# A change to a kernel

A Trainium2 kernel in raw Bass. Each change is traced through the code before it is run; then its result is given, and at the end why.

## The inputs

From the reference program:

~~~python
kernel_name = 'mk_xattn_ffn_d1_seqx_r4_2ed512'
~~~

The reference program's inputs, by name, type and shape:

~~~text
x: float32 [128, 128, 256]
ctx_1024: float32 [128, 128, 256]
L0_xattn_Wq: float32 [256, 256]
L0_xattn_Wk: float32 [256, 256]
L0_xattn_Wv: float32 [256, 256]
L0_xattn_Wo: float32 [256, 256]
L0_ffn_shared_up: float32 [2, 128, 256]
L0_ffn_shared_down: float32 [2, 256, 128]
L0_ffn_routed_up: float32 [16, 128, 256]
L0_ffn_routed_down: float32 [16, 256, 128]
L0_ffn_router_w: float32 [16, 256]
~~~

## The kernel

This version passes the check below. Parts that the changes do not touch are left out, as marked.

~~~python
import concourse.bass as bass
from concourse import mybir
from contextlib import ExitStack
F32 = mybir.dt.float32
F32R = mybir.dt.float32r
BF16 = mybir.dt.bfloat16
I32 = mybir.dt.int32
ALU = mybir.AluOpType
ACT = mybir.ActivationFunctionType
AX = mybir.AxisListType
P = 128
B, S, E = 128, 128, 256
KC = E // P
NH, HD = 16, 16
GT = 4
G = B // GT
T = GT * P
NSH, NRT, TOPK, EH = 2, 16, 4, 128
NX = NSH + NRT
HW = 2 * HD
SCALE = 1.0 / HD ** 0.5
EPS = 1e-5
RT = 512
NT = (B * S * TOPK + NRT * (RT - 1)) // RT
SETS = -(-NT // 4)
SET = 4 * RT
NU = NT + G
W = E + 2 * NRT
AHEAD = 6
ATT_BANKS = {"S": [0, 1, 2, 3], "K0": [4], "K1": [6], "Q0": [4], "Q1": [6], "VA": [4], "VB": [6], "PV": [5], "OTR": [7],
             "MT": [5], "OT": [7], "XT": [1, 2], "XT2": [1, 2], "RL": [1], "RK": [1], "OP": [0], "ST": [4, 5, 6, 7]}
FFN_BANKS = {"TR": lambda u: [0, 1], "U": lambda r: [2 + r % 2], "DN": lambda u: [4 + 2 * (u % 2), 5 + 2 * (u % 2)]}
def attention_steps():
    out = [("LN1", 0), ("NA1", 0), ("XT", 0), ("K0", 0), ("K1", 0), ("Q0", 0), ("Q1", 0), ("VA", 0), ("VB", 0), ("VA", 1), ("VB", 1),
           ("LN1", 1), ("NA1", 1), ("XT", 1), ("S", 0), ("MT", 0), ("ST", 0)]
    for n in range(B):
        g, i = divmod(n, GT)
        first, second, third, after = {
            0: (("K0", g + 1), ("K1", g + 1), ("RK", g - 2), [("R2", g - 2)]),
            1: (("Q0", g + 1), ("Q1", g + 1), ("XT2", g - 1), [("LN1", g + 2)]),
            2: (("VA", 2 * g + 2), ("VB", 2 * g + 2), ("RL", g - 1), []),
            3: (("VA", 2 * g + 3), ("VB", 2 * g + 3), ("XT", g + 2), [("LN2", g), ("R1", g - 1), ("WS", g)])}[i]
        s = TOPK * (n - 2 * GT - 1)
        out += [("S", n + 1), ("SC", s), first, ("PV", n), ("SC", s + 1)]
        if i == 2:
            out.append(("NA1", g + 2))
        out += [second, ("OTR", n)]
        if i == 0:
            out.append(("NA2", g - 1))
        out += [("SC", s + 2), third, ("OT", n), ("SC", s + 3), ("MT", n + 1), ("OP", n), ("ST", n + 1)]
        out += after
    g = G
    out += [("RK", g - 2), ("R2", g - 2), ("NA2", g - 1), ("XT2", g - 1), ("RL", g - 1), ("R1", g - 1), ("RK", g - 1), ("R2", g - 1)]
    out += [("SC", k) for k in range(TOPK * (B - 2 * GT - 1), TOPK * B)]
    last = {"SC": TOPK * B, "S": B, "MT": B, "ST": B, "VA": 2 * G, "VB": 2 * G}
    return [(name, n) for name, n in out if 0 <= n < last.get(name, B if name in ("PV", "OTR", "OT", "OP") else G)]
def ffn_units():
    out = [("S", g) for g in range(AHEAD)]
    rest = G - AHEAD
    g = AHEAD
    for t in range(NT):
        out.append(("R", t))
        while g < G and (g - AHEAD + 1) * NT <= (t + 1) * (rest + 1):
            out.append(("S", g))
            g += 1
    return out
UNITS = ffn_units()
UPS = [(u, k) for u, (kind, _) in enumerate(UNITS) for k in range(1 if kind == "R" else NSH)]
BLOCK = {n: u for u, (kind, n) in enumerate(UNITS) if kind == "R"}
def ffn_steps():
    out, up = [], 0
    for u in range(-2, NU + 1):
        if 0 <= u < NU:
            while up < len(UPS) and UPS[up][0] == u:
                out.append(("U", up))
                up += 1
        if u + 2 < NU:
            kind, n = UNITS[u + 2]
            out.append(("TR", u + 2))
            if kind == "R":
                out.append(("PAY", n))
        if 0 < u:
            out.append(("DN", u - 1))
        if u + 2 < NU and UNITS[u + 2][0] == "R":
            out.append(("WC", UNITS[u + 2][1]))
    return out
ATT = attention_steps()
FFN = ffn_steps()
def ordinals():
    count, seen = [0] * 8, {}
    for steps, banks in ((ATT, lambda name, n: ATT_BANKS.get(name, [])),
                         (FFN, lambda name, n: FFN_BANKS[name](n) if name in FFN_BANKS else [])):
        for name, n in steps:
            for b in banks(name, n):
                count[b] += 1
                seen[b, name, n] = count[b]
    return seen
NTH = ordinals()
def program(nc, x, ctx_t, wq, wk, wv, wo, wall_in, rw, out):
    es = ExitStack()
    with es:
        def sem(name):
            return es.enter_context(nc.semaphore(name))
        def sb(name, shape, dt=F32):
            return es.enter_context(nc.sbuf_tensor(name, shape, dt))
        xs = nc.dram_tensor("xs", (SETS * SET, W), F32).ap()
        yt = nc.dram_tensor("yt", (B * S * TOPK + SET, E), F32).ap()
        x2d = nc.dram_tensor("x2d", (B * S, E), F32).ap()
        yd = nc.dram_tensor("yd", (B * S, E), F32).ap()
        td = nc.dram_tensor("td", (P, 2), I32).ap()
# ... lines 111 to 121 left out
        top = sb("top", [P, GT, 8])
        rest = sb("rest", [P, GT, NRT + TOPK])
        gm = [sb(f"gm{k}", [P, GT + 1, NRT], BF16) for k in range(2)]
        key = sb("key", [P, GT, NRT])
        pk = sb("pk", [P, GT, 8])
        ones = sb("ones", [P, GT * NRT], BF16)
# ... lines 128 to 139 left out
        wall = routed.enter_context(nc.sbuf_tensor("wall", [P, NRT, 2, 2, E], F32R))
        early = ExitStack()
        def sa(name, shape, dt=F32):
            return early.enter_context(nc.sbuf_tensor(name, shape, dt))
# ... lines 144 to 151 left out
        xn = sa("xn", [P, GT, E])
        xt = sa("xt", [P, KC, T])
        km = [sa(f"km{k}", [P, KC, GT, 2, P]) for k in range(2)]
        qt = [sa(f"qt{k}", [P, KC, T]) for k in range(2)]
        vp = [sa(f"vp{k}", [P, GT, NH, HW]) for k in range(2)]
        pr = sa("pr", [P, NH, P])
        mb = sa("mb", [P, NH], BF16)
        ms = [sa(f"ms{k}", [P, 4, 32]) for k in range(2)]
        mt = [sa(f"mt{k}", [P, P], BF16) for k in range(2)]
        osb = sa("osb", [P, 4, P])
        rd = sa("rd", [P, NH])
        o = sa("o", [P, NH, HD])
        ot = sa("ot", [P, KC, P])
        stage = [sa(f"stage{k}", [P, 1, 2, E]) for k in range(2)]
        st1, mv1, ve1, rs1 = sa("st1", [P, GT, 6]), sa("mv1", [P, GT, 2]), sa("ve1", [P, GT]), sa("rs1", [P, GT])
        ng1, nb1, ng2, nb2 = (sa(k, [P, GT]) for k in ("ng1", "nb1", "ng2", "nb2"))
        st2, mv2, ve2, rs2 = sa("st2", [P, GT, 6]), sa("mv2", [P, GT, 2]), sa("ve2", [P, GT]), sa("rs2", [P, GT])
        early.close()
        late = ExitStack()
        def sc(name, shape, dt=F32):
            return late.enter_context(nc.sbuf_tensor(name, shape, dt))
        xr = [sc(f"xr{k}", [P, GT, W]) for k in range(3)]
        wt = [sc(f"wt{k}", [P, 2, 2, E], F32R) for k in range(3)]
        xh = [sc(f"xh{k}", [P, KC, T], F32R) for k in range(2)]
        xl = [sc(f"xl{k}", [P, KC, T], F32R) for k in range(2)]
        xf = [sc(f"xf{k}", [P, KC, T]) for k in range(2)]
        act = sc("act", [P, 2, NSH, T])
        hh = sc("hh", [P, 4, T], F32R)
        hl = sc("hl", [P, 4, T], F32R)
        yo = [sc(f"yo{k}", [P, GT, E]) for k in range(4)]
        yr = [sc(f"yr{k}", [P, GT, E]) for k in range(2)]
        gt = sc("gt", [P, 8, GT])
        ix = sc("ix", [P, 8, GT], I32)
        late.close()
        routed.close()
        gb = [es.enter_context(nc.sbuf_tensor(f"gb{k}", [P, GT, TOPK, E], F32)) for k in range(4)]
        rr = [es.enter_context(nc.sbuf_tensor(f"rr{k}", [P, GT, E], F32)) for k in range(4)]
        banks = [es.enter_context(nc.psum_tensor(f"A{b}", [P, 512], F32)) for b in range(8)]
        w_in, ctx_in, x_in = sem("w_in"), [sem(f"ctx_in{k}") for k in range(2)], [sem(f"x_in{k}") for k in range(2)]
        const_pool, const_dve, const_set, pool_set = sem("const_pool"), sem("const_dve"), sem("const_set"), sem("pool_set")
        fill = [sem(f"fill{b}") for b in range(8)]
        drain = [sem(f"drain{b}") for b in range(8)]
        ln1_st, ln1_mv, ln1_ve, ln1_rs, xn_ready = sem("ln1_st"), sem("ln1_mv"), sem("ln1_ve"), sem("ln1_rs"), sem("xn_ready")
        ln1_pw, ln2_pw = sem("ln1_pw"), sem("ln2_pw")
        m_hi, m_lo = sem("m_hi"), sem("m_lo")
        rd_ready, y_ready = sem("rd_ready"), sem("y_ready")
        ln2_st, ln2_mv, ln2_ve, ln2_rs, xn2_ready = sem("ln2_st"), sem("ln2_mv"), sem("ln2_ve"), sem("ln2_rs"), sem("xn2_ready")
        y_kept, x2_kept = [sem(f"y_kept{k}") for k in range(4)], [sem(f"x2_kept{k}") for k in range(4)]
        r_max, r1, r_exp, r_mask, r2, rows_set = sem("r_max"), sem("r1"), sem("r_exp"), sem("r_mask"), sem("r2"), sem("rows_set")
        sent = [sem(f"sent{k}") for k in range(4)]
        stage_in, stage_hi, stage_done = [sem(f"stage_in{k}") for k in range(2)], sem("stage_hi"), sem("stage_done")
        table, table_iota, table_set, table_out, table_in = sem("table"), sem("table_iota"), sem("table_set"), sem("table_out"), sem("table_in")
        xr_in = [sem(f"xr_in{k}") for k in range(3)]
        blank_set, emptied = sem("blank_set"), [sem(f"emptied{k}") for k in range(4)]
        wc, x_hi, paid = sem("wc"), sem("x_hi"), sem("paid")
        gelu, h_hi = sem("gelu"), sem("h_hi")
        yr_in, yr_kept = [sem(f"yr_in{k}") for k in range(2)], [sem(f"yr_kept{k}") for k in range(2)]
        put = [sem(f"put{k}") for k in range(4)]
        gb_in, rr_in = [sem(f"gb_in{k}") for k in range(4)], [sem(f"rr_in{k}") for k in range(4)]
        add_done, added, stored = sem("add_done"), sem("added"), [sem(f"stored{k}") for k in range(4)]
        block = es.enter_context(nc.Block())
        def wait(eng, s, v):
            if v > 0:
                eng.wait_ge(s, v)
        def wait_filled(eng, b, stg, n):
            eng.wait_ge(fill[b], NTH[b, stg, n])
        def wait_drained(eng, b, stg, n):
            eng.wait_ge(drain[b], NTH[b, stg, n])
        def wait_free(eng, b, stg, n):
            wait(eng, drain[b], NTH[b, stg, n] - 1)
        def run(steps, parts):
            for name, n in steps:
                if name in parts:
                    parts[name](n)
        def block_rows(table_, off):
            return table_[bass.ds(off, RT), :].rearrange("(p q) e -> p q e", q=GT)
        def token_rows(table_, g):
            return table_[g * T:(g + 1) * T, :].rearrange("(i s) e -> s i e", i=GT)
        @block.sync
        def _(sp):
            def load_x(g):
                sp.dma_start(xb[g % 4][:, :, :], x[g * GT:(g + 1) * GT, :, :].rearrange("b s e -> s b e"))\
                    .then_inc(x_in[g % 2], 16)
            def load_ctx(g):
                sp.dma_start(cg[g % 2][:, :, :], ctx_t[:, g * T:(g + 1) * T].rearrange("(c p) t -> p c t", p=P))\
                    .then_inc(ctx_in[g % 2], 16)
            def LN1(g):
                if g < 2:
                    return
                wait(sp, y_kept[g % 4], 16 * (g // 4))
                load_x(g)
            def VB(n):
                g, k = divmod(n, 2)
                if k == 1 and g + 2 < G:
                    wait_filled(sp, 6, "VB", n)
                    load_ctx(g + 2)
            def LN2(g):
                sp.wait_ge(y_ready, GT * (g + 1))
                sp.dma_start(token_rows(yd, g), xb[g % 4][:, :, :]).then_inc(y_kept[g % 4], 16)
                sp.wait_ge(xn2_ready, GT * (g + 1))
                sp.dma_start(token_rows(x2d, g), x2[g % 4][:, :, 0:E]).then_inc(x2_kept[g % 4], 16)
                if g + 5 < SETS:
                    make_empty(g + 5)
            def WS(g):
                if g + 2 < NRT:
                    sp.wait_ge(stage_done, g + 1)
                    load_weights(g + 2)
            def make_empty(k):
                rows = xs[k * SET:(k + 1) * SET, :].rearrange("(p r) w -> p r w", p=P)
                sp.dma_start(rows[:, :, 0:E], empty[:, :].unsqueeze(1).broadcast_to([P, 4 * GT, E])).then_inc(emptied[k % 4], 16)
                sp.dma_start(rows[:, :, E:W], blank[:, :, :]).then_inc(emptied[k % 4], 16)
            def load_weights(r):
                sp.dma_start(stage[r % 2][:, :, :, :], wall_in[:, NSH + r:NSH + r + 1, :, :]).then_inc(stage_in[r % 2], 16)
# ... lines 265 to 275 left out
            for k in range(5):
                make_empty(k)
            run(ATT, {"LN1": LN1, "VB": VB, "LN2": LN2, "WS": WS})
            def load_y(g):
                sp.dma_start(yr[g % 2][:, :, :], token_rows(yd, g)).then_inc(yr_in[g % 2], 16)
            def load_unit(u):
                kind, n = UNITS[u]
                if kind == "R":
                    if n == 0:
                        for k in range(4):
                            sp.wait_ge(sent[k], 16 * TOPK * B // 4)
                    sp.dma_start(xr[u % 3][:, :, :], block_rows(xs, n * RT)).then_inc(xr_in[u % 3], 16)
                else:
                    sp.dma_start(xr[u % 3][:, :, 0:E], token_rows(x2d, n)).then_inc(xr_in[u % 3], 16)
                    if n < 2:
                        load_y(n)
            for k in range(4):
                sp.wait_ge(y_kept[k], 16 * (G // 4))
                sp.wait_ge(x2_kept[k], 16 * (G // 4))
            for u in range(3):
                load_unit(u)
            sp.wait_ge(table_set, 1)
            sp.dma_start(td, tab[:, :]).then_inc(table_out, 16)
            sp.wait_ge(table_out, 16)
            sp.dma_start(flat[0:1, :], td.rearrange("(o p) k -> o (p k)", o=1)).then_inc(table_in, 16)
            def DN(u):
                kind, n = UNITS[u]
                if kind == "S":
                    for b in FFN_BANKS["DN"](u):
                        wait_drained(sp, b, "DN", u)
                    sp.dma_start(token_rows(yd, n), yr[n % 2][:, :, :]).then_inc(yr_kept[n % 2], 16)
                    if 0 < n < G - 1:
                        sp.wait_ge(yr_kept[(n - 1) % 2], 16 * ((n - 1) // 2 + 1))
                        load_y(n + 1)
            def TR(u):
                if u + 3 < NU:
                    wait_filled(sp, 1, "TR", u)
                    kind, n = UNITS[u]
                    if kind == "R":
                        sp.wait_ge(paid, 2 * (n + 1))
                    load_unit(u + 3)
            run(FFN, {"TR": TR, "DN": DN})
            for k in range(4):
                sp.wait_ge(put[k], 16 * GT * len(range(k, NT, 4)))
            for k in range(2):
                sp.wait_ge(yr_kept[k], 16 * (G // 2))
            def load_gathered(g):
                sp.dma_start(gb[g % 4][:, :, :, :].rearrange("p i k e -> p (i k e)"),
                             yt[g * P * GT * TOPK:(g + 1) * P * GT * TOPK, :].rearrange("(p r) e -> p (r e)", p=P))\
                    .then_inc(gb_in[g % 4], 16)
            def load_rest(g):
                sp.dma_start(rr[g % 4][:, :, :], token_rows(yd, g)).then_inc(rr_in[g % 4], 16)
            for g in range(4):
                load_gathered(g)
                load_rest(g)
            for g in range(G):
                sp.wait_ge(added, g + 1)
                sp.dma_start(token_rows(out, g), rr[g % 4][:, :, :]).then_inc(stored[g % 4], 16)
                if g + 4 < G:
                    load_gathered(g + 4)
                if 0 < g < G - 3:
                    sp.wait_ge(stored[(g - 1) % 4], 16 * ((g - 1) // 4 + 1))
                    load_rest(g + 3)
            for k in range(4):
                sp.wait_ge(stored[k], 16 * (G // 4))
        @block.tensor
        def _(pe):
            mm, tr = nc.tensor.matmul, nc.tensor.transpose
            def project(b, w, c, src, cols=slice(0, T)):
                for k in range(KC):
                    ins = mm(banks[b][:, :], w[:, k, c * P:(c + 1) * P], src[:, k, cols], start=k == 0, stop=k == KC - 1)
                ins.then_inc(fill[b], 1)
            def K0(g):
                pe.wait_ge(ctx_in[g % 2], 16 * (g // 2 + 1))
                wait_free(pe, 4, "K0", g)
                project(4, wks, 0, cg[g % 2])
            def K1(g):
                wait_free(pe, 6, "K1", g)
                project(6, wks, 1, cg[g % 2])
            def Q0(g):
                wait_drained(pe, 1, "XT", g)
                wait_drained(pe, 2, "XT", g)
                wait_free(pe, 4, "Q0", g)
                project(4, wqs, 0, xt)
            def Q1(g):
                wait_free(pe, 6, "Q1", g)
                project(6, wqs, 1, xt)
            def values(n, half, b, stg):
                g, k = divmod(n, 2)
                i = 2 * k + half
                wait_free(pe, b, stg, n)
                for c in range(KC):
                    ins = mm(banks[b][:, 0:E], cg[g % 2][:, c, i * P:(i + 1) * P], wvs[:, c, :], start=c == 0, stop=c == KC - 1)
                ins.then_inc(fill[b], 1)
            def VA(n):
                values(n, 0, 4, "VA")
            def VB(n):
                values(n, 1, 6, "VB")
            def XT(g):
                wait_free(pe, 1, "XT", g)
                wait_free(pe, 2, "XT", g)
                for i in range(GT):
                    pe.wait_ge(xn_ready, g * GT + i + 1)
                    for c in range(KC):
                        ins = tr(banks[1 + c][:, i * P:(i + 1) * P], xn[:, i, c * P:(c + 1) * P], ident[:, :])
                        if i == GT - 1:
                            ins.then_inc(fill[1 + c], 1)
# ... lines 383 to 398 left out
            def MT(n):
                pe.wait_ge(m_lo, n + 1)
                wait_free(pe, 5, "MT", n)
                tr(banks[5][:, 0:P], ms[n % 2][:, :, :].rearrange("p b k -> p (b k)"), ident[:, :])\
                    .then_inc(fill[5], 1)
# ... lines 404 to 419 left out
            def PV(n):
                g, i = divmod(n, GT)
                stg = "VA" if i % 2 == 0 else "VB"
                wait_drained(pe, 4 if i % 2 == 0 else 6, stg, 2 * g + i // 2)
                wait_free(pe, 5, "PV", n)
                for b in range(4):
# ... lines 426 to 431 left out
            def OTR(n):
                wait_drained(pe, 5, "PV", n)
                wait_free(pe, 7, "OTR", n)
                for b in range(4):
                    ins = tr(banks[7][:, b * P:(b + 1) * P], osb[:, b, :], ident[:, :])
                ins.then_inc(fill[7], 1)
            def OT(n):
                wait_drained(pe, 7, "OTR", n)
                flat = o[:, :, :].rearrange("p h d -> p (h d)")
                for c in range(KC):
                    ins = tr(banks[7][:, c * P:(c + 1) * P], flat[:, c * P:(c + 1) * P], ident[:, :])
                ins.then_inc(fill[7], 1)
            def OP(n):
                wait_drained(pe, 7, "OT", n)
                wait_free(pe, 0, "OP", n)
                for c in range(KC):
                    ins = mm(banks[0][:, 0:E], ot[:, c, :], wos[:, c, :], start=c == 0, stop=c == KC - 1)
                ins.then_inc(fill[0], 1)
            def XT2(g):
                wait_free(pe, 1, "XT2", g)
                wait_free(pe, 2, "XT2", g)
                for i in range(GT):
                    pe.wait_ge(xn2_ready, g * GT + i + 1)
                    for c in range(KC):
                        ins = tr(banks[1 + c][:, i * P:(i + 1) * P], x2[g % 4][:, i, c * P:(c + 1) * P], ident[:, :])
                        if i == GT - 1:
                            ins.then_inc(fill[1 + c], 1)
            def RL(g):
                wait_drained(pe, 1, "XT2", g)
                wait_drained(pe, 2, "XT2", g)
                wait_free(pe, 1, "RL", g)
                for i in range(GT):
                    for c in range(KC):
                        ins = mm(banks[1][:, i * NRT:(i + 1) * NRT], t32[:, c, i * P:(i + 1) * P], wr[:, c, :],
                                 start=c == 0, stop=c == KC - 1)
                ins.then_inc(fill[1], 1)
# ... lines 468 to 478 left out
            pe.wait_ge(w_in, 96)
            run(ATT, {"K0": K0, "K1": K1, "Q0": Q0, "Q1": Q1, "VA": VA, "VB": VB, "XT": XT, "S": Sc, "MT": MT, "ST": ST,
                      "PV": PV, "OTR": OTR, "OT": OT, "OP": OP, "XT2": XT2, "RL": RL, "RK": RK})
            def TR(u):
                pe.wait_ge(xr_in[u % 3], 16 * (u // 3 + 1))
                for c in range(KC):
                    wait_free(pe, c, "TR", u)
                for c in range(KC):
                    for q in range(GT):
                        ins = tr(banks[c][:, q * P:(q + 1) * P], xr[u % 3][:, q, c * P:(c + 1) * P], ident[:, :])
                    ins.then_inc(fill[c], 1)
            def U(r):
                u, part = UPS[r]
                kind, n = UNITS[u]
                b = 2 + r % 2
                for c in range(KC):
                    wait_drained(pe, c, "TR", u)
                wait_free(pe, b, "U", r)
                if kind == "R":
                    pe.wait_ge(wc, n + 1)
                    w = wt[n % 3]
                    passes = [(w[:, 0, kw, c * P:(c + 1) * P], m[n % 2][:, c, :])
                              for c in range(KC) for kw, m in ((0, xh), (0, xl), (1, xh))]
                else:
                    w = wsh[:, part, 0, :]
                    passes = [(w[:, c * P:(c + 1) * P], xf[n % 2][:, c, :]) for c in range(KC)]
                for k, (wgt, m) in enumerate(passes):
                    ins = mm(banks[b][:, :], wgt, m, start=k == 0, stop=k == len(passes) - 1)
                ins.then_inc(fill[b], 1)
            def DN(u):
                kind, n = UNITS[u]
                if kind == "R":
                    wait_drained(pe, 2 + UPS.index((u, 0)) % 2, "U", UPS.index((u, 0)))
                else:
                    for k in range(NSH):
                        r = UPS.index((u, k))
                        wait_drained(pe, 2 + r % 2, "U", r)
                own = FFN_BANKS["DN"](u)
                for b in own:
                    wait_free(pe, b, "DN", u)
                for q in range(GT):
                    dst = banks[own[q // 2]][:, (q % 2) * E:(q % 2 + 1) * E]
                    tok = slice(q * P, (q + 1) * P)
                    if kind == "R":
                        w = wt[n % 3][:, 1, :, :]
                        passes = [(h[:, n % 4, tok], w[:, kw, :]) for h, kw in ((hh, 0), (hl, 0), (hh, 1))]
                    else:
                        passes = [(act[:, n % 2, k, tok], wsh[:, k, 1, :]) for k in range(NSH)]
                    for k, (h, w) in enumerate(passes):
                        ins = mm(dst, h, w, start=k == 0, stop=k == len(passes) - 1)
                    if q % 2 == 1:
                        ins.then_inc(fill[own[q // 2]], 1)
            run(FFN, {"TR": TR, "U": U, "DN": DN})
        @block.scalar
        def _(act_e):
            ac = nc.scalar.activation
            def keys(g, c, b, stg):
                wait_filled(act_e, b, stg, g)
                src = banks[b][:, :].rearrange("p (i t) -> p i t", i=GT)
                for e in range(2):
                    ins = ac(km[g % 2][:, c, :, e, :], src, ACT.Copy, scale=mask[:, e:e + 1])
                ins.then_inc(drain[b], 1)
            def K0(g):
                keys(g, 0, 4, "K0")
            def K1(g):
                keys(g, 1, 6, "K1")
            def Q0(g):
                wait_filled(act_e, 4, "Q0", g)
                ac(qt[g % 2][:, 0, :], banks[4][:, :], ACT.Copy).then_inc(drain[4], 1)
            def Q1(g):
                wait_filled(act_e, 6, "Q1", g)
                ac(qt[g % 2][:, 1, :], banks[6][:, :], ACT.Copy).then_inc(drain[6], 1)
            def XT(g):
                for c in range(KC):
                    wait_filled(act_e, 1 + c, "XT", g)
                    ac(xt[:, c, :], banks[1 + c][:, :], ACT.Copy).then_inc(drain[1 + c], 1)
            def XT2(g):
                for c in range(KC):
                    wait_filled(act_e, 1 + c, "XT2", g)
                    ac(t32[:, c, :], banks[1 + c][:, :], ACT.Copy).then_inc(drain[1 + c], 1)
            def ST(n):
                for b in range(4):
                    wait_filled(act_e, 4 + b, "ST", n)
                    ac(pr[:, 4 * b:4 * b + 4, :].rearrange("p h s -> p (h s)"), banks[4 + b][:, :], ACT.Exp, scale=SCALE)\
                        .then_inc(drain[4 + b], 1)
            def PV(n):
                wait_filled(act_e, 5, "PV", n)
                ac(osb[:, :, :].rearrange("p b s -> p (b s)"), banks[5][:, :], ACT.Copy).then_inc(drain[5], 1)
            def OT(n):
                wait_filled(act_e, 7, "OT", n)
                ac(ot[:, :, :].rearrange("p c s -> p (c s)"), banks[7][:, 0:E], ACT.Copy).then_inc(drain[7], 1)
            def R1(g):
                wait_drained(act_e, 1, "RL", g)
                wait(act_e, r1, 6 * g)
                ac(ex[:, :, :], ls[:, :, :], ACT.Exp).then_inc(r_exp, 1)
            def NA1(g):
                act_e.wait_ge(ln1_rs, g + 1)
                if g > 0:
                    wait_filled(act_e, 1, "XT", g - 1)
                    wait_filled(act_e, 2, "XT", g - 1)
                for i in range(GT):
                    ac(xn[:, i, :], xb[g % 4][:, i, :], ACT.Identity, bias=nb1[:, i:i + 1], scale=rs1[:, i:i + 1])\
                        .then_inc(xn_ready, 1)
            def NA2(g):
                act_e.wait_ge(ln2_rs, g + 1)
                wait(act_e, sent[g % 4], 16 * TOPK * GT * (g // 4))
                wait(act_e, x2_kept[g % 4], 16 * (g // 4))
                for i in range(GT):
                    ac(x2[g % 4][:, i, 0:E], xb[g % 4][:, i, :], ACT.Identity, bias=nb2[:, i:i + 1], scale=rs2[:, i:i + 1])\
                        .then_inc(xn2_ready, 1)
            act_e.wait_ge(const_set, 1)
            run(ATT, {"NA1": NA1, "NA2": NA2, "K0": K0, "K1": K1, "Q0": Q0, "Q1": Q1, "XT": XT, "XT2": XT2, "ST": ST, "PV": PV, "OT": OT, "R1": R1})
            def WC(t):
                if t == 0:
                    act_e.wait_ge(table_in, 16)
                if t >= 3:
                    wait_filled(act_e, FFN_BANKS["DN"](BLOCK[t - 3])[1], "DN", BLOCK[t - 3])
                k = 2 * (t % P) + t // P
                e = act_e.value_load(flat[0:1, k:k + 1], min_val=0, max_val=NRT - 1)
                ac(wt[t % 3][:, :, :, :].rearrange("p a b e -> p (a b e)"),
                   wall[:, bass.ds(e, 1), :, :, :].rearrange("p n a b e -> p (n a b e)"), ACT.Copy).then_inc(wc, 1)
            def TR(u):
                kind, n = UNITS[u]
                for c in range(KC):
                    wait_filled(act_e, c, "TR", u)
                    if kind == "R":
                        ac(xh[n % 2][:, c, :], banks[c][:, :], ACT.Copy).then_inc(x_hi, 1)
                    else:
                        ac(xf[n % 2][:, c, :], banks[c][:, :], ACT.Copy).then_inc(drain[c], 1)
            def U(r):
# ... lines 609 to 614 left out
                else:
                    ac(act[:, n % 2, part, :], b[:, :], ACT.Gelu).then_inc(drain[2 + r % 2], 1)
            def DN(u):
                kind, n = UNITS[u]
                if kind == "R":
                    b = FFN_BANKS["DN"](u)[0]
                    wait_filled(act_e, b, "DN", u)
                    act_e.wait_ge(paid, 2 * (n + 1))
                    wait(act_e, put[n % 4], 16 * GT * (n // 4))
                    for q in range(2):
                        ins = ac(yo[n % 4][:, q, :], banks[b][:, q * E:(q + 1) * E], ACT.Copy, scale=gt[:, n % 8, q:q + 1])
                    ins.then_inc(drain[b], 1)
            run(FFN, {"WC": WC, "TR": TR, "U": U, "DN": DN})
        @block.vector
        def _(dve):
# ... lines 630 to 663 left out
            def values(n, half, b, stg):
                g, k = divmod(n, 2)
                wait_filled(dve, b, stg, n)
                v.tensor_copy(vp[g % 2][:, 2 * k + half, :, 0:HD], banks[b][:, 0:E].rearrange("p (h d) -> p h d", h=NH))\
                    .then_inc(drain[b], 1)
            def VA(n):
                values(n, 0, 4, "VA")
            def VB(n):
                values(n, 1, 6, "VB")
# ... lines 673 to 684 left out
            def OTR(n):
                wait_filled(dve, 7, "OTR", n)
                src = banks[7][:, :].rearrange("p (h w) -> p h w", h=NH)
                v.reciprocal(rd[:, :], src[:, :, HD]).then_inc(rd_ready, 1)
                dve.wait_ge(rd_ready, n + 1)
                v.tensor_tensor(o[:, :, :], src[:, :, 0:HD], rd[:, :].unsqueeze(2).broadcast_to([P, NH, HD]), ALU.mult)\
                    .then_inc(drain[7], 1)
            def MT(n):
                wait_filled(dve, 5, "MT", n)
                v.tensor_copy(mt[n % 2][:, :], banks[5][:, 0:P]).then_inc(drain[5], 1)
            def OP(n):
                g, i = divmod(n, GT)
                wait_filled(dve, 0, "OP", n)
                v.tensor_tensor(xb[g % 4][:, i, :], banks[0][:, 0:E], xb[g % 4][:, i, :], ALU.add).then_inc(drain[0], 1)
                wait_drained(dve, 0, "OP", n)
                v.bn_stats(st2[:, i, :], xb[g % 4][:, i, :]).then_inc(y_ready, 1)
            def LN2(g):
                dve.wait_ge(y_ready, GT * (g + 1))
                wait(dve, ln2_rs, g)
                for i in range(GT):
                    ins = v.bn_aggr(mv2[:, i, :], st2[:, i, :])
                ins.then_inc(ln2_mv, 1)
            def RL(g):
                lg = banks[1][:, 0:GT * NRT].rearrange("p (i r) -> p i r", i=GT)
                wait_filled(dve, 1, "RL", g)
                v.reduce_max(lmax[:, :], lg, AX.X).then_inc(r_max, 1)
                dve.wait_ge(r_max, g + 1)
                v.tensor_tensor(ls[:, :, :], lg, lmax[:, :].unsqueeze(2).broadcast_to([P, GT, NRT]), ALU.subtract)\
                    .then_inc(drain[1], 1)
            def payload(g):
                return x2[g % 4][:, :, E:W].rearrange("p i (r c) -> p i r c", c=2)
            def R1(g):
                done = [6 * g]
                def link(ins):
                    done[0] += 1
                    ins.then_inc(r1, 1)
                    dve.wait_ge(r1, done[0])
                pb = prob[g % 2]
                dve.wait_ge(r_exp, g + 1)
# ... lines 724 to 731 left out
                for i in range(GT):
                    ins = v.match_replace(rest[:, i, :], top[:, i, :], pb[:, i, :], -9.0)
                link(ins)
                v.tensor_scalar(gm[g % 2][:, 0:GT, :], rest[:, :, 0:NRT], 0.0, None, ALU.is_lt).then_inc(r_mask, 1)
            def R2(g):
                done = [10 * g]
                def link(ins):
                    done[0] += 1
                    ins.then_inc(r2, 1)
                    dve.wait_ge(r2, done[0])
                wait_filled(dve, 1, "RK", g)
                rk = banks[1][:, 0:(GT + 1) * NRT].rearrange("p (i r) -> p i r", i=GT + 1)
                each = [P, GT, NRT]
                link(v.tensor_tensor(key[:, :, :], rk[:, 0:GT, :], base[:, :].unsqueeze(1).broadcast_to(each), ALU.add))
                v.tensor_tensor(base[:, :], rk[:, GT, :], base[:, :], ALU.add).then_inc(drain[1], 1)
                wait_drained(dve, 1, "RK", g)
                v.tensor_tensor(over[:, :, :], key[:, :, :], bound[:, :].unsqueeze(1).broadcast_to(each), ALU.is_ge)
                link(v.tensor_tensor(cross[:, :], base[:, :], bound[:, :], ALU.is_gt))
                link(v.tensor_tensor_scan(taken[:, 1:1 + NRT], one16[:, :], cross[:, :], taken[:, 0:1], ALU.mult, ALU.add))
                v.tensor_tensor(pages[:, g, :], taken[:, 1:1 + NRT], cross[:, :], ALU.mult)
                link(v.scalar_tensor_tensor(move[:, :], taken[:, 0:NRT], float(RT), bound[:, :], ALU.mult, ALU.subtract))
                v.tensor_copy(taken[:, 0:1], taken[:, NRT:1 + NRT])
                v.scalar_tensor_tensor(bound[:, :], cross[:, :], float(RT), bound[:, :], ALU.mult, ALU.add)
                v.tensor_tensor(key[:, :, :], key[:, :, :], shift[:, :].unsqueeze(1).broadcast_to(each), ALU.add)
                link(v.tensor_tensor(move[:, :], move[:, :], shift[:, :], ALU.subtract))
                v.tensor_tensor(cross[:, :], cross[:, :], move[:, :], ALU.mult)
                link(v.tensor_tensor(over[:, :, :], over[:, :, :], move[:, :].unsqueeze(1).broadcast_to(each), ALU.mult))
                v.tensor_tensor(shift[:, :], shift[:, :], cross[:, :], ALU.add)
                link(v.tensor_tensor(key[:, :, :], key[:, :, :], over[:, :, :], ALU.add))
                link(v.scalar_tensor_tensor(key[:, :, :], key[:, :, :], 1.0, gm[g % 2][:, 0:GT, :], ALU.add, ALU.mult))
                v.tensor_tensor_scan(place[:, :], ones[:, :], gm[g % 2][:, 0:GT, :].rearrange("p i r -> p (i r)"),
                                     place0[:, g:g + 1], ALU.mult, ALU.add)
                for i in range(GT):
                    ins = v.max(pk[:, i, :], key[:, i, :])
                link(ins)
                v.tensor_copy(payload(g)[:, :, :, 1], place[:, :].rearrange("p (i r) -> p i r", i=GT)).then_inc(rows_set, 1)
                link(v.tensor_scalar(idx[:, g * GT:(g + 1) * GT, :], pk[:, :, 0:TOPK], -1.0, None, ALU.add))
            def WS(g):
                if g < NRT:
                    s = stage[g % 2][:, :, :, :]
                    dve.wait_ge(stage_in[g % 2], 16 * (g // 2 + 1))
                    hi, lo = wall[:, g:g + 1, :, 0, :], wall[:, g:g + 1, :, 1, :]
                    v.tensor_copy(hi, s).then_inc(stage_hi, 1)
                    dve.wait_ge(stage_hi, g + 1)
                    v.tensor_tensor(lo, s, hi.bitcast(F32), ALU.subtract).then_inc(stage_done, 1)
            run(ATT, {"LN1": LN1, "VA": VA, "VB": VB, "S": Sc, "OTR": OTR, "MT": MT, "OP": OP, "LN2": LN2, "RL": RL, "R1": R1,
                      "R2": R2, "WS": WS})
            done = [0]
            def link(ins):
                done[0] += 1
                ins.then_inc(table, 1)
                dve.wait_ge(table, done[0])
            dve.wait_ge(table_iota, 2)
            for c in range(2):
# ... lines 786 to 788 left out
            v.tensor_copy(tab[:, :], owner[:, :]).then_inc(table_set, 1)
            def TR(u):
                kind, n = UNITS[u]
                for c in range(KC if kind == "R" else 0):
                    dve.wait_ge(x_hi, KC * n + c + 1)
                    v.tensor_tensor(xl[n % 2][:, c, :], banks[c][:, :], xh[n % 2][:, c, :].bitcast(F32), ALU.subtract)\
                        .then_inc(drain[c], 1)
            def U(r):
                u, part = UPS[r]
                kind, n = UNITS[u]
                b = 2 + r % 2
                if kind == "R":
                    dve.wait_ge(gelu, n + 1)
                    v.tensor_copy(hh[:, n % 4, :], banks[b][:, :]).then_inc(h_hi, 1)
                    dve.wait_ge(h_hi, n + 1)
                    v.tensor_tensor(hl[:, n % 4, :], banks[b][:, :], hh[:, n % 4, :].bitcast(F32), ALU.subtract)\
                        .then_inc(drain[b], 1)
            def DN(u):
                kind, n = UNITS[u]
                own = FFN_BANKS["DN"](u)
                if kind == "R":
                    wait_filled(dve, own[1], "DN", u)
                    dve.wait_ge(paid, 2 * (n + 1))
                    wait(dve, put[n % 4], 16 * GT * (n // 4))
                    for q in range(2, 4):
                        ins = v.tensor_scalar(yo[n % 4][:, q, :], banks[own[1]][:, (q - 2) * E:(q - 1) * E],
                                              gt[:, n % 8, q:q + 1], None, ALU.mult)
                    ins.then_inc(drain[own[1]], 1)
                else:
                    dve.wait_ge(yr_in[n % 2], 16 * (n // 2 + 1))
                    for k, b in enumerate(own):
                        wait_filled(dve, b, "DN", u)
                        y2 = yr[n % 2][:, 2 * k:2 * k + 2, :].rearrange("p q e -> p (q e)")
                        v.tensor_tensor(y2, banks[b][:, :], y2, ALU.add).then_inc(drain[b], 1)
            run(FFN, {"TR": TR, "U": U, "DN": DN})
            for g in range(G):
                p = g % 4
                dve.wait_ge(gb_in[p], 16 * (g // 4 + 1))
                dve.wait_ge(rr_in[p], 16 * (g // 4 + 1))
                pair = [gb[p][:, :, k:k + 2, :].rearrange("p i k e -> p i (k e)") for k in (0, 2)]
                v.tensor_tensor(pair[0], pair[0], pair[1], ALU.add).then_inc(add_done, 1)
                dve.wait_ge(add_done, 2 * g + 1)
                v.tensor_tensor(rr[p][:, :, :], rr[p][:, :, :], gb[p][:, :, 0, :], ALU.add).then_inc(add_done, 1)
                dve.wait_ge(add_done, 2 * g + 2)
                v.tensor_tensor(rr[p][:, :, :], rr[p][:, :, :], gb[p][:, :, 1, :], ALU.add).then_inc(added, 1)
        @block.gpsimd
        def _(pool):
            q = nc.gpsimd
            q.memset(ident[:, :], 0.0).then_inc(pool_set, 1)
            q.memset(lower[:, :], 1.0).then_inc(pool_set, 1)
            q.memset(sel32[:, :, :], 0.0).then_inc(pool_set, 1)
            q.iota(place0[:, :], pattern=[[GT * TOPK * P, G]], base=-1, channel_multiplier=GT * TOPK,
                   allow_small_or_imprecise_dtypes=True).then_inc(pool_set, 1)
            q.iota(page_of[:, :], pattern=[[P, 2]], base=1, channel_multiplier=1,
                   allow_small_or_imprecise_dtypes=True).then_inc(table_iota, 1)
            q.iota(names[:, :], pattern=[[1, NRT]], base=0, channel_multiplier=0,
                   allow_small_or_imprecise_dtypes=True).then_inc(table_iota, 1)
            q.iota(blank[:, :, :], pattern=[[1, 4 * GT], [0, 2 * NRT]], base=B * S * TOPK, channel_multiplier=4 * GT,
                   allow_small_or_imprecise_dtypes=True).then_inc(blank_set, 1)
            q.memset(empty[:, :], 0.0).then_inc(blank_set, 1)
            pool.wait_ge(pool_set, 4)
            q.affine_select(out=ident[:, :], in_=ident[:, :], compare_op=ALU.not_equal, fill=1.0,
                            base=0, pattern=[[-1, P]], channel_multiplier=1).then_inc(const_pool, 1)
            q.affine_select(out=lower[:, :], in_=lower[:, :], compare_op=ALU.is_gt, fill=0.0,
                            base=0, pattern=[[1, P]], channel_multiplier=-1).then_inc(const_pool, 1)
            for k in range(8):
                q.affine_select(out=sel32[:, :, :], in_=sel32[:, :, :], compare_op=ALU.not_equal, fill=-1.0,
                                base=-(32 * (k // 2) + 4 * (k % 2)), pattern=[[-1, 4], [0, P]], channel_multiplier=1)\
                    .then_inc(pool_set if k < 7 else const_pool, 1)
                if k < 7:
                    pool.wait_ge(pool_set, 5 + k)
            def LN1(g):
                pool.wait_ge(ln1_mv, g + 1)
                wait(pool, xn_ready, GT * g)
                q.tensor_scalar(ve1[:, :], mv1[:, :, 1], EPS, None, ALU.add).then_inc(ln1_ve, 1)
                q.tensor_scalar(ng1[:, :], mv1[:, :, 0], -1.0, None, ALU.mult).then_inc(ln1_ve, 1)
                pool.wait_ge(ln1_ve, 2 * (g + 1))
# ... lines 866 to 868 left out
            def LN2(g):
                pool.wait_ge(ln2_mv, g + 1)
                wait(pool, xn2_ready, GT * g)
                q.tensor_scalar(ve2[:, :], mv2[:, :, 1], EPS, None, ALU.add).then_inc(ln2_ve, 1)
                q.tensor_scalar(ng2[:, :], mv2[:, :, 0], -1.0, None, ALU.mult).then_inc(ln2_ve, 1)
                pool.wait_ge(ln2_ve, 2 * (g + 1))
# ... lines 875 to 877 left out
            def SC(s):
                n, k = divmod(s, TOPK)
                g, i = divmod(n, GT)
                if s % (GT * TOPK) == 0:
                    for j in range(5) if g == 0 else [g + 4]:
                        pool.wait_ge(emptied[j % 4], 32 * (j // 4 + 1))
                pool.wait_ge(rows_set, 2 * (g + 1))
# ... lines 885 to 892 left out
            pool.wait_ge(const_dve, 3)
            run(ATT, {"LN1": LN1, "LN2": LN2, "SC": SC})
            def PAY(t):
                u = BLOCK[t]
                pool.wait_ge(xr_in[u % 3], 16 * (u // 3 + 1))
                if t == 0:
                    pool.wait_ge(table_in, 16)
                wait(pool, put[t % 4], 16 * GT * (t // 4 - 1))
                k = 2 * (t % P) + t // P
                e = pool.value_load(flat[0:1, k:k + 1], min_val=0, max_val=NRT - 1)
                pay = xr[u % 3][:, :, E:W].rearrange("p q (r c) -> p c q r", c=2)
                q.tensor_copy(gt[:, t % 8, :].unsqueeze(2), pay[:, 0, :, bass.ds(e, 1)]).then_inc(paid, 1)
                q.tensor_copy(ix[:, t % 8, :].unsqueeze(2), pay[:, 1, :, bass.ds(e, 1)]).then_inc(paid, 1)
            def DN(u):
                kind, n = UNITS[u]
                if kind == "R":
                    for b in FFN_BANKS["DN"](u):
                        wait_drained(pool, b, "DN", u)
                    for k in range(GT):
                        q.indirect_dma_start(yt, bass.IndirectOffsetOnAxis(ap=ix[:, n % 8, k:k + 1], axis=0),
                                             yo[n % 4][:, k, :], None).then_inc(put[n % 4], 16)
            run(FFN, {"PAY": PAY, "DN": DN})
def laid_out(inputs):
    import numpy as np
    def c(a):
        return np.ascontiguousarray(a)
    def heads(w):
        w = np.asarray(w).reshape(4, 2, 2, HD, E).transpose(1, 0, 2, 3, 4)
        return c(w.reshape(E, E).T)
    up = np.concatenate([np.asarray(inputs["L0_ffn_shared_up"]), np.asarray(inputs["L0_ffn_routed_up"])])
    down = np.concatenate([np.asarray(inputs["L0_ffn_shared_down"]), np.asarray(inputs["L0_ffn_routed_down"])])
    up = up.reshape(NX, EH, KC, P).transpose(3, 0, 2, 1).reshape(P, NX, KC * EH)
    down = down.transpose(2, 0, 1)
    return {
        "wq": heads(inputs["L0_xattn_Wq"]),
        "wk": heads(inputs["L0_xattn_Wk"]),
        "wv": c(np.asarray(inputs["L0_xattn_Wv"]).T),
        "wo": c(np.asarray(inputs["L0_xattn_Wo"]).T),
        "wall": c(np.stack([up, down], axis=2)),
        "rw": c(np.asarray(inputs["L0_ffn_router_w"]).T),
    }
def kernel(**inputs):
# ... lines 935 to 941 left out
    args = [nc.dram_tensor(f"in_{k}", a.shape, mybir.dt.from_np(a.dtype), kind="ExternalInput").ap()
            for k, a in arrays.items()]
    out = nc.dram_tensor("out", (B, S, E), F32, kind="ExternalOutput").ap()
    program(nc, *args, out.rearrange("b s e -> (b s) e"))
    r = run_bass_kernel_spmd(nc, [{f"in_{k}": a for k, a in arrays.items()}], core_ids=[0])
    return r.results[0]["out"]
~~~

## The check

Each version is built for the chip and then run in the instruction-level simulator with its race detector on. The run must end, and the outputs must be finite and agree with the reference within bounds. A version can fail by a data race, a semaphore race, a deadlock, NaN or inf, wrong values, a read of memory that it has not written, or a refusal by the build. The simulator fills memory that was never written with NaN and refuses most reads of bytes that still belong to an earlier tile.

## Change 1, to the kernel above

~~~diff
--- before.py
+++ after.py
@@ -27,6 +27,7 @@
 NU = NT + G
 W = E + 2 * NRT
 AHEAD = 6
+LATE = 8
 ATT_BANKS = {"S": [0, 1, 2, 3], "K0": [4], "K1": [6], "Q0": [4], "Q1": [6], "VA": [4], "VB": [6], "PV": [5], "OTR": [7],
              "MT": [5], "OT": [7], "XT": [1, 2], "XT2": [1, 2], "RL": [1], "RK": [1], "OP": [0], "ST": [4, 5, 6, 7]}
 FFN_BANKS = {"TR": lambda u: [0, 1], "U": lambda r: [2 + r % 2], "DN": lambda u: [4 + 2 * (u % 2), 5 + 2 * (u % 2)]}
@@ -56,19 +57,20 @@
     return [(name, n) for name, n in out if 0 <= n < last.get(name, B if name in ("PV", "OTR", "OT", "OP") else G)]
 def ffn_units():
     out = [("S", g) for g in range(AHEAD)]
-    rest = G - AHEAD
+    rest = G - AHEAD - LATE
     g = AHEAD
     for t in range(NT):
         out.append(("R", t))
-        while g < G and (g - AHEAD + 1) * NT <= (t + 1) * (rest + 1):
+        while g < G - LATE and (g - AHEAD + 1) * NT <= (t + 1) * (rest + 1):
             out.append(("S", g))
             g += 1
-    return out
+    return out + [("S", n) for n in range(G - LATE, G)]
 UNITS = ffn_units()
+ORDER = sorted(range(G), key=lambda g: ((g + 1) / (G - LATE) if g < G - LATE else (g - G + LATE + 1.5) / (LATE + 1), g))
 UPS = [(u, k) for u, (kind, _) in enumerate(UNITS) for k in range(1 if kind == "R" else NSH)]
 BLOCK = {n: u for u, (kind, n) in enumerate(UNITS) if kind == "R"}
 def ffn_steps():
-    out, up = [], 0
+    out, up, done = [], 0, 0
     for u in range(-2, NU + 1):
         if 0 <= u < NU:
             while up < len(UPS) and UPS[up][0] == u:
@@ -81,9 +83,16 @@
                 out.append(("PAY", n))
         if 0 < u:
             out.append(("DN", u - 1))
+            if UNITS[u - 1] == ("R", NT - 1):
+                out.append(("OPEN", 0))
+            if u - 1 >= NU - LATE:
+                upto = ORDER.index(UNITS[u - 1][1])
+                while done <= upto:
+                    out.append(("SUM", done))
+                    done += 1
         if u + 2 < NU and UNITS[u + 2][0] == "R":
             out.append(("WC", UNITS[u + 2][1]))
-    return out
+    return out + [("SUM", f) for f in range(done, G)]
 ATT = attention_steps()
 FFN = ffn_steps()
 def ordinals():
@@ -170,8 +179,8 @@
         late = ExitStack()
         def sc(name, shape, dt=F32):
             return late.enter_context(nc.sbuf_tensor(name, shape, dt))
+        wt = [sc(f"wt{k}", [P, 2, 2, E], F32R) for k in range(3)]
         xr = [sc(f"xr{k}", [P, GT, W]) for k in range(3)]
-        wt = [sc(f"wt{k}", [P, 2, 2, E], F32R) for k in range(3)]
         xh = [sc(f"xh{k}", [P, KC, T], F32R) for k in range(2)]
         xl = [sc(f"xl{k}", [P, KC, T], F32R) for k in range(2)]
         xf = [sc(f"xf{k}", [P, KC, T]) for k in range(2)]
@@ -185,7 +194,7 @@
         late.close()
         routed.close()
         gb = [es.enter_context(nc.sbuf_tensor(f"gb{k}", [P, GT, TOPK, E], F32)) for k in range(4)]
-        rr = [es.enter_context(nc.sbuf_tensor(f"rr{k}", [P, GT, E], F32)) for k in range(4)]
+        rr = [es.enter_context(nc.sbuf_tensor(f"rr{k}", [P, GT, E], F32)) for k in range(6)]
         banks = [es.enter_context(nc.psum_tensor(f"A{b}", [P, 512], F32)) for b in range(8)]
         w_in, ctx_in, x_in = sem("w_in"), [sem(f"ctx_in{k}") for k in range(2)], [sem(f"x_in{k}") for k in range(2)]
         const_pool, const_dve, const_set, pool_set = sem("const_pool"), sem("const_dve"), sem("const_set"), sem("pool_set")
@@ -207,8 +216,8 @@
         gelu, h_hi = sem("gelu"), sem("h_hi")
         yr_in, yr_kept = [sem(f"yr_in{k}") for k in range(2)], [sem(f"yr_kept{k}") for k in range(2)]
         put = [sem(f"put{k}") for k in range(4)]
-        gb_in, rr_in = [sem(f"gb_in{k}") for k in range(4)], [sem(f"rr_in{k}") for k in range(4)]
-        add_done, added, stored = sem("add_done"), sem("added"), [sem(f"stored{k}") for k in range(4)]
+        gb_in, rr_in = [sem(f"gb_in{k}") for k in range(4)], [sem(f"rr_in{k}") for k in range(6)]
+        add_done, added, stored = sem("add_done"), sem("added"), [sem(f"stored{k}") for k in range(6)]
         block = es.enter_context(nc.Block())
         def wait(eng, s, v):
             if v > 0:
@@ -300,11 +309,11 @@
             sp.dma_start(flat[0:1, :], td.rearrange("(o p) k -> o (p k)", o=1)).then_inc(table_in, 16)
             def DN(u):
                 kind, n = UNITS[u]
-                if kind == "S":
+                if kind == "S" and n < G - LATE:
                     for b in FFN_BANKS["DN"](u):
                         wait_drained(sp, b, "DN", u)
                     sp.dma_start(token_rows(yd, n), yr[n % 2][:, :, :]).then_inc(yr_kept[n % 2], 16)
-                    if 0 < n < G - 1:
+                    if 0 < n < G - LATE - 1:
                         sp.wait_ge(yr_kept[(n - 1) % 2], 16 * ((n - 1) // 2 + 1))
                         load_y(n + 1)
             def TR(u):
@@ -314,30 +323,33 @@
                     if kind == "R":
                         sp.wait_ge(paid, 2 * (n + 1))
                     load_unit(u + 3)
-            run(FFN, {"TR": TR, "DN": DN})
-            for k in range(4):
-                sp.wait_ge(put[k], 16 * GT * len(range(k, NT, 4)))
-            for k in range(2):
-                sp.wait_ge(yr_kept[k], 16 * (G // 2))
-            def load_gathered(g):
-                sp.dma_start(gb[g % 4][:, :, :, :].rearrange("p i k e -> p (i k e)"),
+            def load_gathered(f):
+                g = ORDER[f]
+                sp.dma_start(gb[f % 4][:, :, :, :].rearrange("p i k e -> p (i k e)"),
                              yt[g * P * GT * TOPK:(g + 1) * P * GT * TOPK, :].rearrange("(p r) e -> p (r e)", p=P))\
-                    .then_inc(gb_in[g % 4], 16)
-            def load_rest(g):
-                sp.dma_start(rr[g % 4][:, :, :], token_rows(yd, g)).then_inc(rr_in[g % 4], 16)
-            for g in range(4):
-                load_gathered(g)
-                load_rest(g)
-            for g in range(G):
-                sp.wait_ge(added, g + 1)
-                sp.dma_start(token_rows(out, g), rr[g % 4][:, :, :]).then_inc(stored[g % 4], 16)
-                if g + 4 < G:
-                    load_gathered(g + 4)
-                if 0 < g < G - 3:
-                    sp.wait_ge(stored[(g - 1) % 4], 16 * ((g - 1) // 4 + 1))
-                    load_rest(g + 3)
-            for k in range(4):
-                sp.wait_ge(stored[k], 16 * (G // 4))
+                    .then_inc(gb_in[f % 4], 16)
+            def load_rest(f):
+                sp.dma_start(rr[f % 6][:, :, :], token_rows(yd, ORDER[f])).then_inc(rr_in[f % 6], 16)
+            def OPEN(_):
+                for k in range(4):
+                    sp.wait_ge(put[k], 16 * GT * len(range(k, NT, 4)))
+                for k in range(2):
+                    sp.wait_ge(yr_kept[k], 16 * ((G - LATE) // 2))
+                for f in range(6):
+                    if f < 4:
+                        load_gathered(f)
+                    load_rest(f)
+            def SUM(f):
+                sp.wait_ge(added, f + 1)
+                sp.dma_start(token_rows(out, ORDER[f]), rr[f % 6][:, :, :]).then_inc(stored[f % 6], 16)
+                if f + 4 < G:
+                    load_gathered(f + 4)
+                if f > 0 and f + 5 < G:
+                    sp.wait_ge(stored[(f - 1) % 6], 16 * ((f - 1) // 6 + 1))
+                    load_rest(f + 5)
+            run(FFN, {"TR": TR, "DN": DN, "OPEN": OPEN, "SUM": SUM})
+            for k in range(6):
+                sp.wait_ge(stored[k], 16 * len(range(k, G, 6)))
         @block.tensor
         def _(pe):
             mm, tr = nc.tensor.matmul, nc.tensor.transpose
@@ -815,22 +827,32 @@
                                               gt[:, n % 8, q:q + 1], None, ALU.mult)
                     ins.then_inc(drain[own[1]], 1)
                 else:
-                    dve.wait_ge(yr_in[n % 2], 16 * (n // 2 + 1))
+                    if n < G - LATE:
+                        y = yr[n % 2]
+                        dve.wait_ge(yr_in[n % 2], 16 * (n // 2 + 1))
+                    else:
+                        f = ORDER.index(n)
+                        y = rr[f % 6]
+                        dve.wait_ge(rr_in[f % 6], 16 * (f // 6 + 1))
                     for k, b in enumerate(own):
                         wait_filled(dve, b, "DN", u)
-                        y2 = yr[n % 2][:, 2 * k:2 * k + 2, :].rearrange("p q e -> p (q e)")
+                        y2 = y[:, 2 * k:2 * k + 2, :].rearrange("p q e -> p (q e)")
                         v.tensor_tensor(y2, banks[b][:, :], y2, ALU.add).then_inc(drain[b], 1)
-            run(FFN, {"TR": TR, "U": U, "DN": DN})
-            for g in range(G):
-                p = g % 4
+            def SUM(g):
+                p, h = g % 4, g % 6
                 dve.wait_ge(gb_in[p], 16 * (g // 4 + 1))
-                dve.wait_ge(rr_in[p], 16 * (g // 4 + 1))
+                dve.wait_ge(rr_in[h], 16 * (g // 6 + 1))
+                if ORDER[g] >= G - LATE:
+                    u = UNITS.index(("S", ORDER[g]))
+                    for b in FFN_BANKS["DN"](u):
+                        wait_drained(dve, b, "DN", u)
                 pair = [gb[p][:, :, k:k + 2, :].rearrange("p i k e -> p i (k e)") for k in (0, 2)]
                 v.tensor_tensor(pair[0], pair[0], pair[1], ALU.add).then_inc(add_done, 1)
                 dve.wait_ge(add_done, 2 * g + 1)
-                v.tensor_tensor(rr[p][:, :, :], rr[p][:, :, :], gb[p][:, :, 0, :], ALU.add).then_inc(add_done, 1)
+                v.tensor_tensor(rr[h][:, :, :], rr[h][:, :, :], gb[p][:, :, 0, :], ALU.add).then_inc(add_done, 1)
                 dve.wait_ge(add_done, 2 * g + 2)
-                v.tensor_tensor(rr[p][:, :, :], rr[p][:, :, :], gb[p][:, :, 1, :], ALU.add).then_inc(added, 1)
+                v.tensor_tensor(rr[h][:, :, :], rr[h][:, :, :], gb[p][:, :, 1, :], ALU.add).then_inc(added, 1)
+            run(FFN, {"TR": TR, "U": U, "DN": DN, "SUM": SUM})
         @block.gpsimd
         def _(pool):
             q = nc.gpsimd
~~~

### Trace

1. Hunks in order.
- `LATE = 8`.
- `ffn_units` puts eight shared units last, and `ORDER` is new.
- `ffn_steps` gains `OPEN` and `SUM`.
- `wt` is allocated before `xr` in `late`.
- `rr`, `rr_in` and `stored` grow from 4 to 6.
- Sync: `DN` stores and reloads `yr` only for n < 24. The tail loop becomes `OPEN` and `SUM`.
- Vector: `DN` for late n adds into `rr`, and the tail becomes `SUM`.

2. Unit counts. NT = 73712 // 512 = 143, G = 32, NU = 175, rest = 18.
- The last early unit g = 23 needs 18*143 = 2574 <= 19(t+1), so it comes at t = 135.
- All 24 early units therefore precede the last block. `("R", 142)` is u = 166, and the late units n = 24..31 are u = 167..174.
- No unit is lost or doubled.

3. `ORDER`. Ties at 1/6, 1/2 and 5/6 are broken by g.
- It runs 0,1,2,3,24,4,5,25,6,7,8,26,9,10,11,27,12,13,28,14,15,16,29,17,18,19,30,20,21,31,22,23.
- Late n sit at f = 4,7,11,15,18,22,26,29.
- After `DN` 167 come `SUM` 0..4, after 168 come 5..7, after 169 come 8..11, and so on. The final 30 and 31 are appended by the return. Every f appears once.

4. Can the vector engine wait for a load that sync issues only after a later sum?
- `DN(168)` waits for f = 7, which is loaded in sync's `SUM(2)`; sums 0..4 come earlier on vector.
- f = 15 is loaded in `SUM(10)`, with sums to 11 done. f = 22 is loaded in `SUM(17)`, with sums to 18 done. f = 29 is loaded in `SUM(24)`, with sums to 26 done.
- f = 4 is loaded in `OPEN`.
- Gathers use slot f%4 and f+4 is issued after `added >= f+1`. No cycle appears.

5. Semaphore totals.
- `yr_kept` waits for 16*12, and 24 early units give 12 stores per parity.
- `load_y(n+1)` for 0 < n < 23 gives n = 2..23, so vector's `16 * (n // 2 + 1)` matches.
- `stored[k]` counts `len(range(k, 32, 6))`, i.e. 6,6,5,5,5,5. `SUM(f)` waits on slot (f-1)%6 before loading f+5, the same slot.

6. Who writes `yd` before `rr` reads it? For early n, sync's `yr` store does, closed by the `yr_kept` waits in `OPEN`. For late n the attention store does, closed by the `y_kept` waits before the FFN. The shared result is then added in `rr`, and `SUM` waits `wait_drained(dve, b, "DN", u)` on both banks before touching that `rr`. That access closes.

7. Eight consecutive shared units: are `xf[n % 2]` and `act[n % 2]` reused too soon?
- Tensor issues U(u) before TR(u+2), and scalar overwrites `xf` only after the fill of TR(u+2). The Trainium skill's TensorE page says matmuls complete in program order.
- `act` is rewritten after U(u) fills, which follows DN(u-2) on tensor. Both close.

8. Now the addresses. `late.close()` and `routed.close()` come before `gb` and `rr` are allocated, so those lie over `wall` and the late buffers.
- `wall` is 16*2*2*256*4 = 65536 bytes per partition.
- `gb` is 4 * 16384 = 65536, so it covers `wall` if `wall` starts `routed`.
- Lines 128 to 139 are left out. The only printed allocation entered in `routed` is `wall`.

9. With offsets from the start of `late`:
- `wt` is 3*4096, covering 0..12288.
- `xr` is 4*288*4 = 4608 each: xr0 12288..16896, xr1 16896..21504, xr2 21504..26112.
- `rr0..2` cover 0..12288, exactly `wt`. `rr3` is 12288..16384, inside xr0. `rr4` is 16384..20480, over xr0 and xr1. `rr5` is 20480..24576, over xr1 and xr2.

10. Are `gb` over `wall` and `rr0..2` over `wt` safe at `OPEN`? `OPEN` waits for every `put`. The last put follows the drains of DN(166), which follow the last down matmul and `WC(142)`. Late shared units read only `wsh`, not `wall` or `wt`. This part closes.

11. Is `xr` dead at `OPEN`? At step u = 167 sync has run TR(169), whose `load_unit(u + 3)` fetched unit 172.
- xr0 receives unit 171 (issued at TR(168)), xr1 unit 172, and xr2 holds unit 170.
- `OPEN` then issues `load_rest(3)`, (4) and (5) into those bytes. Its waits are `put` and `yr_kept` only, with nothing on `xr_in` for 171 or 172 and nothing on tensor's TR(170..172).
- `load_unit(171)` and `load_rest(3)` are thus two DMA writes over the same bytes without a wait. The Trainium skill's DMA page says two DMAs through the same queue are not ordered.

12. Could tensor already have read unit 171? Tensor's TR(171) is in step 169, after DN(167), and no wait in `OPEN` covers it. The reads of `xr[0][:, q, ...]` meet the DMA write of `rr3`.
- In the other direction, sync's TR(170) issues `load_unit(173)` into xr2 after `OPEN`, over `rr5`, whose load is not awaited and whose sum is later. TR(171) writes unit 174 into xr0 over `rr3` and part of `rr4`.
- In the old order `run(FFN, ...)` ended before any `rr` load, and the last put and yr waits followed. Now the loads precede five of the transposes, TR(170..174).

13. Space: `rr` now ends 24576 bytes into `late`, which is about 100000 bytes long, so the top address does not rise. Operand kinds are unchanged.

14. Forecast. Counts and semaphore progress hold. The fault is in the overlay: three of six `rr` buffers lie on live `xr` bytes, with unordered DMA writes and tensor reads. It is met on every schedule as missing order, before wrong values are compared. The reservation is the left-out allocations, which could shift `rr` if `routed` held at least 12288 more bytes. A data race is expected.

Verdict before the run: it fails with a data race (chance of passing: 27 in 100).

### Result

The version failed with a data race.

~~~text
RaceCondition: Single-core race (core 0)
WRITE(rr3) without proper synchronization with prior op READ(xr0) which is PE instruction #14011, but this WRITE is only synchronized with PE instructions through #13986. The current op is SDMA packets on HWDGE queue of SP (qSPDynamicHW) engines 0,1,2,3,4,5,6,7,8,9,10,11,12,13,14,15 (#452 on engine 0).
Prior Instruction I-20827 :  PE Matmult wait:S[drain1]>=427 out=[dt.float32@A0_set:[[512, 128], [1, 128]]] in=[dt.float32@ident_set:[[128, 128], [1, 128]], dt.float32@xr0_set:[[1152, 128], [1, 128]]] start_tensor_calc=True stop_tensor_calc=True is_transpose=True tile_size=(128, 128) tile_position=(0, 0) 
Current Instruction I-1044 :  SP DMACopy out=[dt.float32@rr3_set:[[1024, 128], [256, 4], [1, 256]]] in=[dt.float32@yd_set+393216:[[256, 128], [32768, 4], [1, 256]]] queue=qSPDynamicHW mode=Copy oob_is_err=True cce_op=AluOpType.bypass single_packet=False ant_dge_precooked=True  update:S[rr_in3]+=16
~~~

## Trying a fix

Steps 11 and 12 found it: the message's WRITE of rr3, reading `yd` at 393216 (g = 3), is `load_rest(3)` from `OPEN`; PE #14011 is a transpose still reading xr0, beyond the #13986 that the `put` waits cover. `rr3`, `rr4`, `rr5` need dead bytes.

~~~diff
--- before.py
+++ after.py
@@ -195,5 +195,7 @@
         routed.close()
         gb = [es.enter_context(nc.sbuf_tensor(f"gb{k}", [P, GT, TOPK, E], F32)) for k in range(4)]
-        rr = [es.enter_context(nc.sbuf_tensor(f"rr{k}", [P, GT, E], F32)) for k in range(6)]
+        rr = [es.enter_context(nc.sbuf_tensor(f"rr{k}", [P, GT, E], F32)) for k in range(3)]
+        es.enter_context(nc.sbuf_tensor("rr_gap", [P, 3 * GT * W + GT * E], F32))
+        rr += [es.enter_context(nc.sbuf_tensor(f"rr{k}", [P, GT, E], F32)) for k in range(3, 6)]
         banks = [es.enter_context(nc.psum_tensor(f"A{b}", [P, 512], F32)) for b in range(8)]
         w_in, ctx_in, x_in = sem("w_in"), [sem(f"ctx_in{k}") for k in range(2)], [sem(f"x_in{k}") for k in range(2)]
~~~

The gap of 17920 bytes puts `rr3` to `rr5` at 30208..42496 from the start of `late`, inside `xh` and `xl`, which span 26112..42496. Only routed blocks use those, and the last `put` follows their last reads. The late layout stays as run, and the top stays below the end of `late`. The remaining risks are left-out allocations that shift `rr`, for which 4096 bytes of slack remain, and a hidden fault in the later sums. Chance of passing: 88 in 100.

The patched version passed the check.

The run confirms that `rr3` to `rr5` no longer meet a live buffer, left-out allocations included; the patched version was not run on a chip. The patch cures the fault: it adds no wait and keeps the loads early. It gives up 17920 bytes as an unused gap, which the still longer `late` region already spans. Waiting in `OPEN` for all the transposes up to TR(174) would not do instead: sync issues `load_unit(173)` and `load_unit(174)` only after `OPEN`, so it would deadlock. The sizes of gap and slack were not tested separately.

## Why change 1 failed

The deciding rule comes from the message: the DMA write must be synchronised with the earlier read of the same bytes. A chip could be harmed: nothing keeps `rr3` from replacing unit 171 before its transposes, or being overwritten by its load. Before the change, every `rr` load was issued after `run(FFN, ...)` and the waits on `put` and `yr_kept` that followed it.

The trace in hindsight. Steps 9, 11 and 12 decided it: the offsets, the waits in `OPEN`, and the transposes of unit 171 still to come. Step 8 rested partly on left-out lines 128 to 139 and step 14 kept that doubt; the pair in the message settles that `rr3` meets `xr0`, though not the exact offset. Step 7's claim about `act` rests on the left-out start of scalar `U`; the pass of the patched version agrees with it. The further pairs in steps 11 and 12, `load_unit(171)` against `load_rest(3)` and units 173 and 174 against `rr3` to `rr5`, were not run separately. By the printed sizes the patched version lacks them, as `xr` no longer overlaps `rr3` to `rr5`.

To carry over. When tail loads are moved ahead of the end of a phase whose buffers they overlay, compute the byte ranges of each new buffer and check that the waits before its first write cover the last write and last read of every old buffer beneath it.
